# A change to a kernel

A Trainium2 kernel in raw Bass for eight cores. Each change is traced through the code before it is run; then its result is given, and at the end why.

## The inputs

From the reference program:

~~~python
kernel_name = 'mk_seq_preln_d1_jaxref_1024_e7882f'
def setup_inputs(seed: int = 0):
    np.random.seed(seed)
    _w = jnp.asarray
    def _L0_attn_setup():
        import jax, jax.numpy as jnp
        import numpy as np
        import math
        EMBED_DIM = 1024
        NUM_HEADS = 16
        NUM_KV_HEADS = 16
        DEPTH = 12
        HEAD_DIM = EMBED_DIM // NUM_HEADS // 2
        LAMBDA_INIT = 0.8 - 0.6 * math.exp(-0.3 * DEPTH)
        EPS = 1e-05
        THETA = 0.0001
        def rope(q):
            b, s, h, d = q.shape
            pos = jnp.arange(s, dtype=jnp.float32)[:, None]
            freq = 1.0 / THETA ** (2.0 * jnp.arange(d // 2, dtype=jnp.float32) / d)
            ang = pos * freq
            cos = jnp.cos(ang)[None, :, None, :].astype(q.dtype)
            sin = jnp.sin(ang)[None, :, None, :].astype(q.dtype)
            qr = q.reshape(b, s, h, d // 2, 2)
            q0, q1 = (qr[..., 0], qr[..., 1])
            out = jnp.stack([q0 * cos - q1 * sin, q0 * sin + q1 * cos], axis=-1)
            return out.reshape(q.shape)
        key = jax.random.key(seed)
        ks = jax.random.split(key, 10)
        d = EMBED_DIM
        sd = 1.0 / math.sqrt(d)
        return {'x': jax.random.normal(ks[0], (1, 2048, d), dtype=jnp.float32), 'Wq': jax.random.normal(ks[1], (d, d), dtype=jnp.float32) * sd, 'Wk': jax.random.normal(ks[2], (d, d), dtype=jnp.float32) * sd, 'Wv': jax.random.normal(ks[3], (d, d), dtype=jnp.float32) * sd, 'Wo': jax.random.normal(ks[4], (d, d), dtype=jnp.float32) * sd, 'lambda_q1': jax.random.normal(ks[5], (HEAD_DIM,), dtype=jnp.float32) * 0.1, 'lambda_k1': jax.random.normal(ks[6], (HEAD_DIM,), dtype=jnp.float32) * 0.1, 'lambda_q2': jax.random.normal(ks[7], (HEAD_DIM,), dtype=jnp.float32) * 0.1, 'lambda_k2': jax.random.normal(ks[8], (HEAD_DIM,), dtype=jnp.float32) * 0.1, 'subln_g': jnp.ones((2 * HEAD_DIM,), dtype=jnp.float32)}
    _L0_attn_in = _L0_attn_setup()
    def _L0_ffn_setup():
        import jax, jax.numpy as jnp
        import numpy as np
        B, S, D, E = (4, 4096, 1024, 8)
        key = jax.random.key(seed)
        ks = jax.random.split(key, 6)
        scale = 1.0 / np.sqrt(D)
        return {'tokens': jax.random.normal(ks[0], (B, S, D), dtype=jnp.float32), 'gate_w': jax.random.normal(ks[1], (D, E), dtype=jnp.float32) * scale, 'w0': jax.random.normal(ks[2], (D, D), dtype=jnp.float32) * scale, 'b0': jax.random.normal(ks[3], (D,), dtype=jnp.float32) * 0.01, 'w1': jax.random.normal(ks[4], (D, D), dtype=jnp.float32) * scale, 'b1': jax.random.normal(ks[5], (D,), dtype=jnp.float32) * 0.01}
    _L0_ffn_in = _L0_ffn_setup()
    _d = {
        "L0_attn_x": _L0_attn_in["x"],
        "L0_attn_Wq": _L0_attn_in["Wq"],
        "L0_attn_Wk": _L0_attn_in["Wk"],
        "L0_attn_Wv": _L0_attn_in["Wv"],
        "L0_attn_Wo": _L0_attn_in["Wo"],
        "L0_attn_lambda_q1": _L0_attn_in["lambda_q1"],
        "L0_attn_lambda_k1": _L0_attn_in["lambda_k1"],
        "L0_attn_lambda_q2": _L0_attn_in["lambda_q2"],
        "L0_attn_lambda_k2": _L0_attn_in["lambda_k2"],
        "L0_attn_subln_g": _L0_attn_in["subln_g"],
        "L0_ffn_gate_w": _L0_ffn_in["gate_w"],
        "L0_ffn_w0": _L0_ffn_in["w0"],
        "L0_ffn_b0": _L0_ffn_in["b0"],
        "L0_ffn_w1": _L0_ffn_in["w1"],
        "L0_ffn_b1": _L0_ffn_in["b1"],
    }
    _x0 = _d["L0_attn_x"]
    _d["L0_attn_x"] = jax.random.normal(jax.random.fold_in(jax.random.key(seed), 1), (4, 4096, 1024), dtype=_x0.dtype)
    del _x0
    return _d
~~~

## The kernel

This version passes the check below. Parts that the changes do not touch are left out, as marked.

~~~python
import numpy as np
import ml_dtypes
import concourse.bass as bass
import concourse.mybir as mybir
from concourse.bass_utils import run_bass_kernel_spmd
from contextlib import ExitStack
F32 = mybir.dt.float32
BF16 = mybir.dt.bfloat16
I32 = mybir.dt.int32
AF = mybir.ActivationFunctionType
ALU = mybir.AluOpType
AX = mybir.AxisListType
B, S, D = 4, 4096, 1024
QT = 2048
NT = 32
NCH = 8
LAMBDA_INIT = 0.8 - 0.6 * float(np.exp(-3.6))
EPS = 1e-5
SCALE = float(1.0 / np.sqrt(32.0))
NU = 32
US = 2 * NT
NTL = NU * US
RING = 12
GROUP = 4
XB = 8
BURSTS = (2, 4, 7)
CUTS = (0, 3, 6, NCH)
NORM_STEP = 25
ROOT_STEP = 20
ROOT_BITS = float(0x5F3759DF)
class Count:
    def __init__(self):
        self.n = 0
    def up(self, by=1):
        self.n += by
        return self.n
def unit_order():
    order = [(p, qc) for p in range(4) for qc in range(3)]
    order += [(p, qc) for qc in range(2) for p in (4, 5)]
    order += [(p, qc) for qc in range(2) for p in (6, 7)]
    order += [(p, 2) for p in range(4, 8)]
    order += [(p, 3) for p in range(8)]
    return order
ORDER = unit_order()
FRESH = [u == 0 or ORDER[u][0] != ORDER[u - 1][0] for u in range(32)]
TAIL_AT = (19 * 8, 19 * 8 + 34, 19 * 8 + 68)
CHUNK_AT = {19: 0, 23: 1, 27: 2}
def unit(u):
    return ORDER[u]
def load_number(u):
    return sum(FRESH[:u + 1]) - 1
def last_unit(n):
    return max(u for u in range(NU) if load_number(u) == n)
def key_seq(u, m):
    return 2 * load_number(u) + m
def key_end(ks):
    return (2 * last_unit(ks // 2) + ks % 2 + 1) * NT
def value_seq(u):
    return load_number(u)
def value_end(vs):
    return (2 * last_unit(vs) + 2) * NT
def chunk_stored(qc, b, u):
    return 16 * sum(1 for v in range(u + 1) if ORDER[v][1] == qc and v % 2 == b)
def norm_of(u):
    if u < 15 and u % 5 in (1, 2, 3):
        return (u // 5 + 1, u % 5 - 1)
    return None
def side_of(u, k):
    g = 8 * u + k
# ... lines 70 to 79 left out
    return ()
def burst_of(u, ls):
    slot, r = ls // 8, ls % 8
    places = (3, 4, 7) if slot == 3 and norm_of(u) else BURSTS
    return (slot, places.index(r)) if u < NU and r in places else (None, None)
def tail_slot(u, k):
    for c in range(3):
        if 0 <= 8 * u + k - TAIL_AT[c] < 34:
            return c, 8 * u + k - TAIL_AT[c]
    return None, None
def tail_of(c, s):
    if s < 8:
# ... lines 92 to 101 left out
    return ()
def part_of(u, ls):
    slot, b = burst_of(u, ls)
    labels = side_of(u, slot) if slot is not None else ()
    if len(labels) == 1:
        return labels[0], CUTS[b], CUTS[b + 1]
    if len(labels) == 2:
        c, s = tail_slot(u, slot)
        n = 3 * (s - 9) + b
        if n < 16:
# ... lines 112 to 114 left out
            return ("g", c, t), 4 * n - 8, 4 * n - 4
    return None, 0, 0
def value_order():
    values, sums, k, g = [], [], 0, 0
    for i in range(NTL + US):
        u, ls = i // US, i % US
        busy = part_of(u, ls)[0]
        due, group = [], None
        if not busy and g < NTL // GROUP and i >= GROUP * g + GROUP + 1:
            group = g
# ... lines 125 to 134 left out
def last_labels():
    order = []
    for t in range(4):
        order += [("e", 3, 0, t, 0), ("e", 3, 0, t, 1)]
        if t < 3:
            order.append(("g", 3, t))
        if t == 2:
            order.append(("g", 3, 3))
    return order + [("e", 3, 1, t, h) for t in range(4) for h in range(2)]
LAST = last_labels()
LAST_OUT = [("wo", 3, t, h) for t in range(4) for h in range(2)]
def use_numbers():
    use, rot = {}, {}
    def add(label):
        use[label] = len(use)
        if label[0] in "kq" and label[-1] == 1:
            rot[label[:3]] = len(rot)
# ... lines 152 to 167 left out
    first = len(use)
    for u in range(NU + 1):
        for ls in range(US):
            if ls == NORM_STEP and norm_of(u):
                add(("n",) + norm_of(u))
            label, lo, hi = part_of(u, ls)
            if label and lo == 0:
                add(label)
# ... lines 176 to 179 left out
USE, ROT, FIRST_MAIN, FIRST_END = use_numbers()
VALUES, SUMS = value_order()
def stored_all(kind, q, b):
    return 32 * sum(1 for k, r in ROT.items() if k[:2] == (kind, q) and r % 2 == b)
def square_set(q, ev):
    if q == 0:
        return ((0, None), (0, ("n", 0, 0)), (1, None))[ev]
    return ((0, ("n", 0, 1) if q == 1 else ("n", q - 1, 2)),
            (1, ("n", 0, 2) if q == 1 else ("n", q - 1, 1)),
            (0, ("n", q, 0)))[ev]
def build_program():
    nc = bass.Bass("TRN2", target_bir_lowering=False)
    def din(name, shape, dt=F32):
        return nc.dram_tensor(name, shape, dt, kind="ExternalInput").ap()
    def dint(name, shape, dt=BF16):
        return nc.dram_tensor(name, shape, dt, kind="Internal").ap()
# ... lines 196 to 205 left out
    gvec_d = din("gvec", [128, 1])
    lamv_d = din("lamv", [1, 128])
    cos_d = din("cosT", [128, S], BF16)
    sin_d = din("sinT", [128, S], BF16)
    identb_d = din("identb", [128, 128], BF16)
    identf_d = din("identf", [128, 128])
    ones32_d = din("ones32", [128, 32], BF16)
    blk8_d = din("blk8", [128, 32], BF16)
    out_d = nc.dram_tensor("out", [QT, D], F32, kind="ExternalOutput").ap()
    K_s = dint("K_s", [4, 2, 128, S])
    Q_s = dint("Q_s", [4, 2, 128, QT])
    V_s = dint("V_s", [8, 128, NT * 128])
    M_s = dint("M_s", [4, 8, 512])
    attn_s = dint("attn_s", [D, QT])
    st = ExitStack()
    def sem(name):
        return st.enter_context(nc.semaphore(name))
    def sb(scope, name, shape, dt):
        return scope.enter_context(nc.sbuf_tensor(name, shape, dt))
    def ps(scope, name, shape, dt):
        return scope.enter_context(nc.psum_tensor(name, shape, dt))
    s_cst = sem("s_cst")
    s_idb = sem("s_idb")
    s_lam = sem("s_lam")
    s_tab = [sem(f"s_tab{i}") for i in range(4)]
    s_wk = sem("s_wk")
    s_wq = sem("s_wq")
    s_wv = sem("s_wv")
    s_xld = [sem(f"s_xld{i}") for i in range(XB)]
    s_var = sem("s_var")
    s_lnl = sem("s_lnl")
    s_rstd = sem("s_rstd")
    s_nmr = sem("s_nmr")
    s_h = sem("s_h")
    s_tr = sem("s_tr")
    s_ht = sem("s_ht")
    s_pu = sem("s_pu")
    s_pe = sem("s_pe")
    s_re = sem("s_re")
    s_rt = sem("s_rt")
    s_sqt = sem("s_sqt")
    s_sqv = sem("s_sqv")
    s_kst = [[sem(f"s_kst{q}_{b}") for b in range(2)] for q in range(4)]
    s_qst = [[sem(f"s_qst{q}_{b}") for b in range(2)] for q in range(4)]
    s_vst = [[sem(f"s_vst{q}_{b}") for b in range(2)] for q in range(4)]
    s_mp = sem("s_mp")
    s_ml = sem("s_ml")
    s_ms = sem("s_ms")
    s_mr = sem("s_mr")
    s_mst = sem("s_mst")
    s_kz = sem("s_kz")
    s_kld = [sem(f"s_kld{i}") for i in range(3)]
    s_qld = [sem(f"s_qld{i}") for i in range(3)]
    s_vld = [sem(f"s_vld{i}") for i in range(2)]
    s_smm = sem("s_smm")
    s_se = sem("s_se")
    s_satt = sem("s_satt")
    s_zb = sem("s_zb")
    s_xy = sem("s_xy")
    s_zf = sem("s_zf")
    s_can = sem("s_can")
    s_ast = [[sem(f"s_ast{i}_{b}") for b in range(2)] for i in range(4)]
    s_w2 = sem("s_w2")
    s_atl = sem("s_atl")
    s_x1l = [sem(f"s_x1l{i}") for i in range(4)]
    s_r2 = sem("s_r2")
    s_h2 = sem("s_h2")
    s_h2t = sem("s_h2t")
    s_g1 = sem("s_g1")
    s_g2 = sem("s_g2")
    s_ge = sem("s_ge")
    s_sil = sem("s_sil")
    s_y = sem("s_y")
    s_tt = sem("s_tt")
    s_te = sem("s_te")
    s_fin = [sem(f"s_fin{i}") for i in range(4)]
    s_out = [sem(f"s_out{i}") for i in range(4)]
    s_dv = sem("s_dv")
    identb = sb(st, "identb_s", [128, 128], BF16)
    identf = sb(st, "identf_s", [128, 128], F32)
    ones32 = sb(st, "ones32_s", [128, 32], BF16)
    blk8 = sb(st, "blk8_s", [128, 32], BF16)
    ones8 = sb(st, "ones8", [8, 512], BF16)
    gvec = sb(st, "gvec_s", [128, 1], F32)
    gg = sb(st, "gg_s", [128, 1], F32)
    lamv = sb(st, "lamv_s", [128, 128], F32)
    lamp = sb(st, "lamp", [128, 64], F32)
    lamr = sb(st, "lamr", [128, 8], F32)
    lamneg = sb(st, "lamneg", [128, 1], F32)
    mx = sb(st, "mx", [32, 16], F32)
    red = sb(st, "red", [128, 1], F32)
    mv = sb(st, "mv", [128, 16], F32)
    bst = sb(st, "bst", [128, 24], F32)
    rst = sb(st, "rst", [128, 16], F32)
    rsp = sb(st, "rsp", [128, 32], F32)
    Kb = [sb(st, f"Kb{i}", [128, S], BF16) for i in range(3)]
    xvs = ExitStack()
    xb = [sb(xvs, f"xb{i}", [128, D], F32) for i in range(4)]
    xvs.close()
    Vb = [sb(st, f"Vb{i}", [128, NT * 128], BF16) for i in range(2)]
    Qb = [[sb(st, f"Qb{i}_{m}", [128, 512], BF16) for m in range(2)] for i in range(3)]
    xs = sb(st, "xs", [128, 512], F32)
    asum = sb(st, "asum", [128, 512], F32)
    zt = sb(st, "zt", [128, 512], F32)
    zp = sb(st, "zp", [128, 16], F32)
    zr = sb(st, "zr", [64, 16], F32)
    zq = sb(st, "zq", [128, 16], F32)
    zm = sb(st, "zm", [128, 16], F32)
    zl = sb(st, "zl", [128, 16], F32)
    zi = sb(st, "zi", [128, 16], F32)
    zrep = zt
    hbs = ExitStack()
    hb = [sb(hbs, f"hb{i}", [128, D], BF16) for i in range(2)]
    hbs.close()
    t1 = [sb(st, f"t1_{i}", [128, 512], F32) for i in range(2)]
    anbuf = [sb(st, f"anbuf{i}", [128, 512], BF16) for i in range(2)]
    pts = ExitStack()
    pt = sb(pts, "pt", [128, RING * 1024], BF16)
    pts.close()
    xbs = ExitStack()
    xb += [sb(xbs, f"xb{i}", [128, D], F32) for i in range(4, XB)]
    xbs.close()
    hold = ExitStack()
    sb(hold, "ring_space", [128, RING * 1024], BF16)
    p1 = ExitStack()
    hT = sb(p1, "hT", [128, NCH * S], BF16)
    cosT = sb(p1, "cos_s", [128, S], BF16)
    sinT = sb(p1, "sin_s", [128, S], BF16)
    wk = sb(p1, "wk_s", [128, NCH * 256], BF16)
    wq = sb(p1, "wq_s", [128, NCH * 256], BF16)
    wv = sb(p1, "wv_s", [128, NCH * 256], BF16)
    tec = sb(p1, "tec", [128, 512], F32)
    tes = sb(p1, "tes", [128, 512], F32)
    tos = sb(p1, "tos", [128, 512], F32)
# ... lines 340 to 380 left out
    PRO_BANKS = (psP, psX, psY, psZ, pr[0], pr[1])
    OUT_BANKS = (psX, psY, psZ, psP, pn[0], pn[1], pn[2], pn[3])
    END_BANKS = (psZ, psP, pn[0], pn[1], pn[2], pn[3])
    def bank_of(label):
        k = USE[label]
        if k < FIRST_MAIN:
            return PRO_BANKS[k % 6]
        if k < FIRST_END:
            return psP
        if label in LAST_OUT:
            return OUT_BANKS[LAST_OUT.index(label)]
        return END_BANKS[LAST.index(label) % 6]
    def taken_before(label):
        k = USE[label]
        if k < FIRST_MAIN:
            return max(k - 5, 0)
        if k < FIRST_END:
            return k
        n = LAST.index(label)
        return USE[LAST_OUT[2 + n] if n < 6 else LAST[n - 6]] + 1
    def tanh_of(c, e, t):
        return h2[t % 2] if c < 3 or t < 2 else h2f[t % 2]
    hT_v = hT.rearrange("p (c t) -> p c t", c=NCH)
    attn_v = attn_s.rearrange("(g p) t -> p g t", p=128)
    def sync_program(sp):
        def load_tile(t):
            if t >= XB:
                sp.wait_ge(s_h, t - XB + 1)
            sp.dma_start(out=xb[t % XB][:, :], in_=x_d[t * 128:(t + 1) * 128, :]
                         ).then_inc(s_xld[t % XB], 16)
# ... lines 411 to 442 left out
        def load_values(u):
            vs, p = value_seq(u), unit(u)[0]
            for i in range(2):
                sp.wait_ge(s_vst[p // 2][i], 128)
            if vs >= 2:
                sp.wait_ge(s_satt, value_end(vs - 2))
            sp.dma_start(out=Vb[vs % 2][:, :], in_=V_s[p, :, :]).then_inc(s_vld[vs % 2], 16)
# ... lines 450 to 465 left out
        def load_shifts(u):
            p = unit(u)[0]
            q, b = p // 2, u % 3
            sp.wait_ge(s_mst, 16 * (q + 1))
            for m in range(2):
                for hd in range(2):
                    m8 = 4 * (p % 2) + 2 * hd + m
                    sp.dma_start(out=Qb[b][m][64 * hd + 32:64 * hd + 33, :],
                                 in_=M_s[q, m8:m8 + 1, :]).then_inc(s_qld[b], 16)
        def load_chunk(c):
            n = NCH if c < 3 else NCH - 1
            for b in range(2):
                sp.wait_ge(s_ast[c][b], chunk_stored(c, b, NU - 1 if c < 3 else NU - 2))
            if c == 0:
                sp.wait_ge(s_w2, 16)
# ... lines 481 to 484 left out
            for t in range(4):
# ... lines 486 to 488 left out
                sp.dma_start(out=x1[t][:, :], in_=x_d[r:r + 128, :]).then_inc(s_x1l[t], 16)
        for u in range(NU):
            new = FRESH[u]
            if new:
# ... lines 493 to 510 left out
    def tensor_program(te):
        te.wait_ge(s_idb, 16)
        def open_use(label):
            if taken_before(label) > 0:
                te.wait_ge(s_pe, taken_before(label))
            return bank_of(label)
# ... lines 517 to 538 left out
        def norms(q, ev):
            bank = open_use(("n", q, ev))
            sq = (sqA, sqB)[square_set(q, ev)[0]]
            c0 = 4 if ev == 1 else 0
            te.wait_ge(s_sqv, ROT[("q", q, 3) if ev == 2 else ("k", q, c0 + 3)] + 1)
            for j in range(4):
                mm = te.matmul(bank[32 * j:32 * j + 32, :], blk8[:, :], sq[j][:, :],
                               start=True, stop=True, tile_position=(0, 32 * j),
                               skip_group_check=True)
            mm.then_inc(s_pu, 1)
# ... lines 549 to 624 left out
        def out_proj(label, lo, hi):
            _, c, t, h = label
            bank = open_use(label) if lo == 0 else bank_of(label)
            if lo == 0:
                te.wait_ge(s_w2, 16 * 6)
                te.wait_ge(s_atl, 16 * (c + 1))
            for cc in range(lo, hi):
                mm = te.matmul(bank[:, :], attT[:, cc * 512 + t * 128:cc * 512 + t * 128 + 128],
                               wo[:, cc * D + h * 512:cc * D + h * 512 + 512],
                               start=(cc == 0), stop=(cc == NCH - 1), skip_group_check=True)
            if hi == NCH:
                mm.then_inc(s_pu, 1)
        def turn_h2(label, lo, hi):
            _, c, t, a = label
            bank = open_use(label) if lo == 0 else bank_of(label)
            if lo == 0:
                te.wait_ge(s_h2, 4 * c + t + 1)
            for j in range(lo // 2, hi // 2):
                f = (4 * a + j) * 128
                mm = te.transpose(bank[:, j * 128:j * 128 + 128], h2[t % 2][:, f:f + 128], identf[:, :])
            if hi == NCH:
                mm.then_inc(s_pu, 1)
# ... lines 647 to 659 left out
        def expert(label, lo, hi):
            _, c, e, t, h = label
            bank = open_use(label) if lo == 0 else bank_of(label)
            if lo == 0:
                te.wait_ge(s_h2t, 8 * c + 2 * t + 2)
            for cc in range(lo, hi):
                mm = te.matmul(bank[:, :], h2T[t][:, cc * 128:cc * 128 + 128],
                               wT[e][:, cc * D + h * 512:cc * D + h * 512 + 512],
                               start=(cc == 0), stop=(cc == NCH - 1), skip_group_check=True)
            if hi == NCH:
                mm.then_inc(s_pu, 1)
        def side(label, lo, hi):
            kind = label[0]
            if kind in "kqv":
                project(label, lo, hi)
            elif kind == "wo":
                out_proj(label, lo, hi)
            elif kind == "t":
                turn_h2(label, lo, hi)
            elif kind == "g":
                gate(label, lo, hi)
            else:
                expert(label, lo, hi)
        for i in range(NTL + US):
            u, ls = i // US, i % US
            if i < NTL:
                score_tile(i)
            if SUMS[i] is not None:
                sum_tiles(SUMS[i])
            for k in VALUES[i]:
                value_tile(k)
            if u < NU and ls == NORM_STEP and norm_of(u):
                norms(norm_of(u)[0], norm_of(u)[1])
            label, lo, hi = part_of(u, ls)
            if label:
                side(label, lo, hi)
        def last_proj(t, h, lo, hi):
            bank = bank_of(("wo", 3, t, h))
            for cc in range(lo, hi):
                mm = te.matmul(bank[:, :], attT[:, cc * 512 + t * 128:cc * 512 + t * 128 + 128],
                               wo[:, cc * D + h * 512:cc * D + h * 512 + 512],
                               start=(cc == 0), stop=(cc == NCH - 1), skip_group_check=True)
            return mm
# ... lines 703 to 719 left out
        last_proj(1, 1, 0, NCH - 1)
        te.wait_ge(s_zf, 2 * NU)
        last_proj(1, 0, 0, NCH - 1)
        te.wait_ge(s_xy, 2 * NU)
        last_proj(0, 0, 0, NCH - 1)
        last_proj(0, 1, 0, NCH - 1)
        te.wait_ge(s_can, NU)
        for t in range(4):
            for h in range(2):
# ... lines 729 to 735 left out
    def vector_program(ve):
        dv = Count()
        def step(inst):
            inst.then_inc(s_dv, 1)
            ve.wait_ge(s_dv, dv.up())
        def inverse_root(y, x, a):
            step(ve.tensor_scalar(y.bitcast(I32), x.bitcast(I32), -0.5, ROOT_BITS, op0=ALU.mult,
                                  op1=ALU.add))
            for _ in range(3):
                step(ve.scalar_tensor_tensor(a, y, -0.5, y, op0=ALU.mult, op1=ALU.mult))
                step(ve.tensor_tensor(a, a, x, op=ALU.mult))
                step(ve.scalar_tensor_tensor(y, a, 1.5, y, op0=ALU.add, op1=ALU.mult))
        ve.memset(ones8[:, :], 1.0)
        def lambda_products():
            ve.wait_ge(s_cst, 80)
            ve.tensor_scalar(gg[:, :], gvec[:, :], float(1.0 - LAMBDA_INIT), None, op0=ALU.mult)
            ve.tensor_tensor(lamp[:, 0:32], lamv[:, 0:32], lamv[:, 32:64], op=ALU.mult)
            step(ve.tensor_tensor(lamp[:, 32:64], lamv[:, 64:96], lamv[:, 96:128], op=ALU.mult))
            ve.reduce_sum(lamr[:, 0:1], lamp[:, 0:32], axis=AX.X)
            ve.reduce_sum(lamr[:, 1:2], lamp[:, 32:64], axis=AX.X).then_inc(s_lam, 1)
        def lambda_weight():
            ve.wait_ge(s_lam, 2)
            step(ve.tensor_tensor(lamr[:, 4:5], lamr[:, 2:3], lamr[:, 3:4], op=ALU.subtract))
            step(ve.tensor_scalar(lamneg[:, :], lamr[:, 4:5], float(LAMBDA_INIT), -1.0, op0=ALU.add,
                                  op1=ALU.mult))
        def stats(t):
            a, o = t % XB, 2 * (t % XB)
            b0 = 12 * (t % 2)
            ve.wait_ge(s_xld[a], 16 * (t // XB + 1))
            ve.bn_stats(bst[:, b0:b0 + 6], xb[a][:, 0:512])
            step(ve.bn_stats(bst[:, b0 + 6:b0 + 12], xb[a][:, 512:1024]))
            step(ve.bn_aggr(mv[:, o:o + 2], bst[:, b0:b0 + 12]))
            ve.tensor_scalar(rsp[:, a:a + 1], mv[:, o + 1:o + 2], float(EPS), None, op0=ALU.add
                             ).then_inc(s_var, 1)
        def shift(t):
            a, o = t % XB, 2 * (t % XB)
            ve.wait_ge(s_rstd, t + 1)
            ve.tensor_scalar(rsp[:, 16 + a:17 + a], mv[:, o:o + 1], rsp[:, 8 + a:9 + a], -1.0,
                             op0=ALU.mult, op1=ALU.mult).then_inc(s_nmr, 1)
        def rotate(label):
# ... lines 776 to 790 left out
        def keep_values(label):
            _, q, vt = label
            ve.wait_ge(s_pu, USE[label] + 1)
            if vt >= 2:
                ve.wait_ge(s_vst[q][vt % 2], 16 * (vt // 2))
            elif q >= 1:
                ve.wait_ge(s_vst[q - 1][vt % 2], 128)
            ve.tensor_copy(vst[vt % 2][:, :], bank_of(label)[:, :]).then_inc(s_pe, 1)
        def largest(q, ev):
            label = ("n", q, ev)
            ve.wait_ge(s_pu, USE[label] + 1)
            ve.reduce_max(red[:, :], bank_of(label)[:, :], axis=AX.X).then_inc(s_pe, 1)
            ve.wait_ge(s_pe, USE[label] + 1)
            for j in range(4):
                i = ve.tensor_copy(mx[:, 4 * ev + j:4 * ev + j + 1], red[32 * j:32 * j + 32, :])
            step(i)
        def shift_product():
            ve.reduce_max(mx[:, 12:13], mx[:, 0:8], axis=AX.X)
            step(ve.reduce_max(mx[:, 13:14], mx[:, 8:12], axis=AX.X))
            ve.tensor_tensor(mx[:, 14:15], mx[:, 12:13], mx[:, 13:14], op=ALU.mult).then_inc(s_mp, 1)
        def shift_row(q):
            ve.wait_ge(s_ms, q + 1)
            if q >= 1:
                ve.wait_ge(s_mst, 16 * q)
            ve.tensor_scalar(mrow[:, :], ones8[:, :], mx[0:8, 15:16], -1.0, op0=ALU.mult,
                             op1=ALU.mult).then_inc(s_mr, 1)
        for t in range(3):
            stats(t)
        shift(0)
        for t in range(NT + 5):
            if t + 1 < NT:
                shift(t + 1)
            if t + 3 < NT:
                stats(t + 3)
            if t == 3:
                lambda_products()
            if t == 6:
                lambda_weight()
            c, part = (t - 1) // 4 - 1, (t - 1) % 4
            if c < 0:
                continue
            if part == 0:
                rotate(("k", 0, c, 0))
                rotate(("k", 0, c, 1))
            elif part == 1 and c < 4:
                rotate(("q", 0, c, 0))
                rotate(("q", 0, c, 1))
            elif part >= 2:
                keep_values(("v", 0, 2 * c + part - 2))
            if c == 4 and part == 1:
                largest(0, 0)
                largest(0, 2)
        largest(0, 1)
        shift_product()
        shift_row(0)
        def take_sums(n):
            if n % 2 == 0 and n >= 2:
                ve.wait_ge(s_can, n // 2)
            ve.wait_ge(s_zb, (n + 1) * NT // GROUP)
            ve.transpose(zt[:, :], psZ[:, :]).then_inc(s_zf, 1)
            ve.wait_ge(s_zf, n + 1)
        def take_values(n):
            ve.wait_ge(s_satt, (n + 1) * NT)
            step(ve.tensor_copy(xs[:, :], psX[:, :]))
            ve.tensor_tensor(asum[:, :], xs[:, :], psY[:, :], op=ALU.add).then_inc(s_xy, 1)
        def invert():
            zt3 = zt.rearrange("p (b r) -> p b r", r=32)
            step(ve.tensor_tensor(zr[0:64, :], zt3[0:64, :, 0], zt3[64:128, :, 0], op=ALU.add))
            step(ve.reciprocal(zr[0:64, :], zr[0:64, :]))
            for part in range(4):
                h0 = 32 * (part // 2)
                i = ve.tensor_copy(zq[32 * part:32 * part + 32, :], zr[h0:h0 + 32, :])
            step(i)
        def spread(small):
            step(ve.transpose(zrep.rearrange("p (b r) -> p b r", r=32)[:, :, :],
                              small[:, :].unsqueeze(2).to_broadcast([128, 16, 32])))
        def first_map(u):
            ve.wait_ge(s_xy, 2 * u + 1)
            step(ve.tensor_tensor(t1[u % 2][:, :], asum[:, :], zrep[:, :], op=ALU.mult))
        def second_map(u):
            ve.wait_ge(s_xy, 2 * u + 2)
            step(ve.tensor_tensor(xs[:, :], asum[:, :], zrep[:, :], op=ALU.mult))
            step(ve.scalar_tensor_tensor(t1[u % 2][:, :], xs[:, :], lamneg[:, 0:1], t1[u % 2][:, :],
                                         op0=ALU.mult, op1=ALU.add))
        def turn_squares(u):
            step(ve.tensor_tensor(xs[:, :], t1[u % 2][:, :], t1[u % 2][:, :], op=ALU.mult))
            step(ve.transpose(zt[:, :], xs[:, :]))
        def mean_square():
            step(ve.reduce_sum(zp[:, :], zt.rearrange("p (b r) -> p b r", r=32)[:, :, :], axis=AX.X))
            for g in range(4):
                h0 = 64 * (g // 2)
                step(ve.tensor_tensor(zm[32 * g:32 * g + 32, :], zp[h0:h0 + 32, :],
                                      zp[h0 + 32:h0 + 64, :], op=ALU.add))
            step(ve.tensor_scalar(zm[:, :], zm[:, :], 1.0 / 64, float(EPS), op0=ALU.mult, op1=ALU.add))
        def finish_unit(u):
            spread(zi)
            if u >= 2:
                p, qc = unit(u - 2)
                ve.wait_ge(s_ast[qc][u % 2], chunk_stored(qc, u % 2, u - 2))
            dst = anbuf[u % 2][:, :]
            if u == NU - 1:
                ve.wait_ge(s_pu, USE[("wo", 2, 3, 1)] + 1)
                dst = attT[:, (NCH - 1) * 512:NCH * 512]
            ve.scalar_tensor_tensor(dst, t1[u % 2][:, :], gg[:, 0:1], zrep[:, :],
                                    op0=ALU.mult, op1=ALU.mult).then_inc(s_can, 1)
        def add_residual(label):
            _, c, t, h = label
            ve.wait_ge(s_pu, USE[label] + 1)
            ve.wait_ge(s_x1l[t], 16 * (c + 1))
            ve.tensor_tensor(x1[t][:, h * 512:h * 512 + 512], bank_of(label)[:, :],
                             x1[t][:, h * 512:h * 512 + 512], op=ALU.add).then_inc(s_pe, 1)
        def keep_turned(label):
            _, c, t, a = label
            ve.wait_ge(s_pu, USE[label] + 1)
            if 4 * c + t >= 2:
                ve.wait_ge(s_h2t, 2 * (4 * c + t - 2) + a + 1)
            ve.tensor_copy(h2f[t % 2][:, a * 512:a * 512 + 512], bank_of(label)[:, :]
                           ).then_inc(s_pe, 1)
        def keep_logits(label):
            _, c, t = label
            ve.wait_ge(s_pu, USE[label] + 1)
            ve.tensor_copy(lg[:, 8 * t:8 * t + 8], bank_of(label)[:, 0:8]).then_inc(s_pe, 1)
        def keep_expert(label):
            _, c, e, t, h = label
            ve.wait_ge(s_pu, USE[label] + 1)
            if e == 0 and c >= 1 and h == 0:
                ve.wait_ge(s_out[t], 16 * c)
            if e == 1:
                ve.wait_ge(s_y, 8 * c + t + 1)
            ve.tensor_tensor(zb[t][:, h * 512:h * 512 + 512], bank_of(label)[:, :],
                             bbc[e][:, h * 512:h * 512 + 512], op=ALU.add).then_inc(s_pe, 1)
        def take(label):
            kind = label[0]
            if kind in "kq":
                rotate(label)
            elif kind == "v":
                keep_values(label)
            elif kind == "wo":
                add_residual(label)
            elif kind == "t":
                keep_turned(label)
            elif kind == "g":
                keep_logits(label)
            else:
                keep_expert(label)
        def stats2(c, t):
            ve.wait_ge(s_pe, USE[("wo", c, t, 1)] + 1)
            ve.bn_stats(bst[:, 0:6], x1[t][:, 0:512])
            step(ve.bn_stats(bst[:, 6:12], x1[t][:, 512:1024]))
            step(ve.bn_aggr(mv[:, 2 * t:2 * t + 2], bst[:, 0:12]))
            if t == 3:
                step(ve.tensor_scalar(rst[:, 0:4], mv[:, 0:8].rearrange("p (t k) -> p t k", k=2)[:, :, 1],
                                      float(EPS), None, op0=ALU.add))
                inverse_root(rst[:, 4:8], rst[:, 0:4], rst[:, 8:12])
        def normalize2(c, t):
            if 4 * c + t >= 2:
                ct = (c, t - 2) if t >= 2 else (c - 1, t + 2)
                ve.wait_ge(s_pu, USE[("t", ct[0], ct[1], 1)] + 1)
            ve.tensor_scalar(h2[t % 2][:, :], x1[t][:, :], mv[:, 2 * t:2 * t + 1], rst[:, 4 + t:5 + t],
                             op0=ALU.subtract, op1=ALU.mult).then_inc(s_h2, 1)
        def first_choice(c):
# ... lines 952 to 967 left out
        def gate_factors(c):
            ve.wait_ge(s_ge, 2 * c + 2)
            step(ve.reduce_sum(gs[:, 20:24], lgd.rearrange("p (t e) -> p t e", e=8)[:, :, :], axis=AX.X))
            step(ve.reciprocal(gs[:, 24:28], gs[:, 20:24]))
            ve.scalar_tensor_tensor(gs[:, 32:36], gs[:, 4:8], 0.5, gs[:, 24:28], op0=ALU.mult,
                                    op1=ALU.mult)
            step(ve.tensor_tensor(gs[:, 28:32], gs[:, 12:16], gs[:, 40:44], op=ALU.mult))
            step(ve.scalar_tensor_tensor(gs[:, 36:40], gs[:, 28:32], 0.5, gs[:, 24:28], op0=ALU.mult,
                                         op1=ALU.mult))
        def mix(c, e, t):
            ve.wait_ge(s_sil, 8 * c + 4 * e + t + 1)
            step(ve.scalar_tensor_tensor(zb[t][:, :], tanh_of(c, e, t)[:, :], 1.0, zb[t][:, :],
                                         op0=ALU.add, op1=ALU.mult))
        def add_expert(c, e, t):
            dst = (x1[t], zb[t])[e]
            ve.scalar_tensor_tensor(dst[:, :], zb[t][:, :], gs[:, 32 + 4 * e + t:33 + 4 * e + t],
                                    x1[t][:, :], op0=ALU.mult, op1=ALU.add).then_inc(s_y, 1)
        def after(c, s):
            if s < 8 and s % 2 == 1:
                stats2(c, s // 2)
            if s == 8:
                normalize2(c, 0)
                normalize2(c, 1)
            if s in (9, 11):
                normalize2(c, (s - 5) // 2)
            if s == 15:
                first_choice(c)
            if s in (17, 19, 21, 23):
                mix(c, 0, (s - 17) // 2)
            if s == 18:
                gate_factors(c)
                add_expert(c, 0, 0)
            if s in (19, 21, 23):
                add_expert(c, 0, (s - 17) // 2)
            if s in (26, 28, 30, 32):
                mix(c, 1, (s - 26) // 2)
                add_expert(c, 1, (s - 26) // 2)
        for i in range(NTL + US):
            u, ls = i // US, i % US
            if ls == 1 and u >= 1:
                take_sums(2 * u - 1)
            if ls == 33 and u < NU:
                take_sums(2 * u)
            if ls == 3 and u >= 1:
                take_values(2 * u - 1)
            if ls == 35 and u < NU:
                take_values(2 * u)
            label, lo, hi = part_of(u, ls)
            if label and hi == NCH:
                take(label)
            slot, b = burst_of(u, ls)
            if b == 2 and tail_slot(u, slot)[0] is not None:
                after(*tail_slot(u, slot))
            if (ls == 8 and u >= 1) or (ls == 40 and u < NU):
                invert()
                spread(zq)
            if ls == 8 and u >= 1:
                second_map(u - 1)
            if ls == 16 and u >= 1:
                turn_squares(u - 1)
                mean_square()
            if ls == ROOT_STEP and u >= 1:
                inverse_root(zi[:, :], zm[:, :], zl[:, :])
            if ls == 40 and u < NU:
                first_map(u)
            if u < NU and ls == NORM_STEP and norm_of(u):
                largest(norm_of(u)[0], norm_of(u)[1])
                if norm_of(u)[1] == 2:
                    shift_product()
            if ls == 28 and u >= 1:
                finish_unit(u - 1)
            if ls == 31 and u < NU and norm_of(u) and norm_of(u)[1] == 2:
                shift_row(norm_of(u)[0])
        def stats_last(t):
            ve.wait_ge(s_pe, USE[("wo", 3, t, 1)] + 1)
            ve.bn_stats(bst[:, 0:6], x1[t][:, 0:512])
            step(ve.bn_stats(bst[:, 6:12], x1[t][:, 512:1024]))
            step(ve.bn_aggr(mv[:, 2 * t:2 * t + 2], bst[:, 0:12]))
            step(ve.tensor_scalar(rst[:, t:t + 1], mv[:, 2 * t + 1:2 * t + 2], float(EPS), None,
                                  op0=ALU.add))
            inverse_root(rst[:, 4 + t:5 + t], rst[:, t:t + 1], rst[:, 8 + t:9 + t])
            ve.tensor_scalar(rst[:, 12 + t:13 + t], mv[:, 2 * t:2 * t + 1], rst[:, 4 + t:5 + t], -1.0,
                             op0=ALU.mult, op1=ALU.mult).then_inc(s_r2, 1)
        def add_half(t, h):
            ve.wait_ge(s_sil, 28 + 2 * t + h + 1)
            f = slice(h * 512, h * 512 + 512)
            step(ve.scalar_tensor_tensor(zb[t][:, f], tanh_of(3, 1, t)[:, f], 1.0, zb[t][:, f],
                                         op0=ALU.add, op1=ALU.mult))
            ve.scalar_tensor_tensor(zb[t][:, f], zb[t][:, f], gs[:, 36 + t:37 + t], x1[t][:, f],
                                    op0=ALU.mult, op1=ALU.add).then_inc(s_y, 1)
        for t in range(4):
            take(("wo", 3, t, 0))
            take(("wo", 3, t, 1))
            stats_last(t)
        for label in LAST:
            take(label)
            if label == ("g", 3, 3):
                first_choice(3)
            if label == ("e", 3, 0, 3, 1):
                gate_factors(3)
                for t in range(2):
                    mix(3, 0, t)
                    add_expert(3, 0, t)
            if label[0] == "e" and label[2] == 1:
                t, h = label[3], label[4]
                if h == 0 and t >= 1:
                    add_half(t - 1, 1)
                if h == 1:
                    if t < 2:
                        mix(3, 0, t + 2)
                        add_expert(3, 0, t + 2)
                    add_half(t, 0)
        add_half(3, 1)
    def scalar_program(sc):
        def lambda_exps():
            sc.wait_ge(s_lam, 1)
            sc.activation(lamr[:, 2:3], lamr[:, 0:1], AF.Exp)
            sc.activation(lamr[:, 3:4], lamr[:, 1:2], AF.Exp).then_inc(s_lam, 1)
        def rstd(t):
            a = t % XB
            sc.wait_ge(s_var, t + 1)
            sc.activation(rsp[:, 24 + a:25 + a], rsp[:, a:a + 1], AF.Ln).then_inc(s_lnl, 1)
            sc.wait_ge(s_lnl, t + 1)
            sc.activation(rsp[:, 8 + a:9 + a], rsp[:, 24 + a:25 + a], AF.Exp, scale=-0.5
                          ).then_inc(s_rstd, 1)
        def normalize(t):
            a, b = t % XB, t % 2
            sc.wait_ge(s_nmr, t + 1)
            if t >= 2:
                sc.wait_ge(s_tr, t - 1)
            sc.activation(hb[b][:, :], xb[a][:, :], AF.Identity, bias=rsp[:, 16 + a:17 + a],
                          scale=rsp[:, 8 + a:9 + a]).then_inc(s_h, 1)
        def keep_turned(t):
            sc.wait_ge(s_tr, t + 1)
            sc.copy(hT_v[:, :, t * 128:(t + 1) * 128],
                    trb[t % 2].rearrange("p (c f) -> p c f", c=NCH)[:, :, :]).then_inc(s_ht, 1)
        rstd(0)
        rstd(1)
        for t in range(NT):
            normalize(t)
            if t >= 1:
                keep_turned(t - 1)
            if t + 2 < NT:
                rstd(t + 2)
            if t == 5:
                lambda_exps()
        keep_turned(NT - 1)
        def shift_root(q):
            sc.wait_ge(s_mp, q + 1)
            sc.activation(mx[:, 14:15], mx[:, 14:15], AF.Ln).then_inc(s_ml, 1)
            sc.wait_ge(s_ml, q + 1)
            sc.activation(mx[:, 15:16], mx[:, 14:15], AF.Exp, scale=0.5).then_inc(s_ms, 1)
        def gate_exp(c):
            sc.wait_ge(s_g1, c + 1)
            sc.activation(lgd[:, :], lgd[:, :], AF.Exp).then_inc(s_ge, 1)
            sc.wait_ge(s_g2, c + 1)
            sc.activation(gs[:, 40:44], gs[:, 16:20], AF.Exp).then_inc(s_ge, 1)
        def tanh_half(c, e, t):
            sc.wait_ge(s_pe, USE[("e", c, e, t, 1)] + 1)
            if c == 3:
                sc.wait_ge(s_h2t, 32)
            elif e == 0 and t < 2:
                sc.wait_ge(s_pu, USE[("t", c, t + 2, 1)] + 1)
            else:
                sc.wait_ge(s_y, 8 * c + 4 * e + t - 1)
            sc.activation(tanh_of(c, e, t)[:, :], zb[t][:, :], AF.Tanh, scale=0.5).then_inc(s_sil, 1)
        def between(c, s):
            if s == 16:
                gate_exp(c)
            if s in (17, 19, 21, 23):
                tanh_half(c, 0, (s - 17) // 2)
            if s in (26, 28, 30, 32):
                tanh_half(c, 1, (s - 26) // 2)
        shift_root(0)
        sc.wait_ge(s_pe, FIRST_MAIN)
        for i in range(NTL + US):
            u, ls = i // US, i % US
            p, r = i % 2, i % RING
            if i < NTL:
                sc.wait_ge(s_smm, i + 1)
                if i >= RING and (i - RING) % GROUP == 0:
                    sc.wait_ge(s_zb, (i - RING) // GROUP + 1)
                    sc.wait_ge(s_satt, i - RING + GROUP)
                sc.activation(pt[:, r * 1024:r * 1024 + 1024], psS[:, p * 1024:p * 1024 + 1024],
                              AF.Exp, scale=SCALE).then_inc(s_se, 1)
            if ls == 29 and u < NU and norm_of(u) and norm_of(u)[1] == 2:
                shift_root(norm_of(u)[0])
            slot, b = burst_of(u, ls)
            if b == 1 and tail_slot(u, slot)[0] is not None:
                between(*tail_slot(u, slot))
        def normalize_last(t):
            sc.wait_ge(s_r2, t + 1)
            if t < 2:
                sc.wait_ge(s_y, 20 + t + 3)
            else:
                sc.wait_ge(s_tt, 2 * (t - 2) + 2)
            sc.activation(h2[t % 2][:, :], x1[t][:, :], AF.Identity, bias=rst[:, 12 + t:13 + t],
                          scale=rst[:, 4 + t:5 + t]).then_inc(s_h2, 1)
        def keep_last(t):
            for a, bank in ((0, psX), (1, psY)):
                sc.wait_ge(s_tt, 2 * t + a + 1)
                sc.wait_ge(s_h2t, 2 * (12 + t - 2) + a + 1)
                sc.copy(h2f[t % 2][:, a * 512:a * 512 + 512], bank[:, :]).then_inc(s_te, 1)
        def tanh_last(t, h):
            f = slice(h * 512, h * 512 + 512)
            sc.wait_ge(s_pe, USE[("e", 3, 1, t, h)] + 1)
            sc.wait_ge(s_y, (25, 26, 27, 30)[t])
            sc.activation(tanh_of(3, 1, t)[:, f], zb[t][:, f], AF.Tanh, scale=0.5).then_inc(s_sil, 1)
        for t in range(4):
            normalize_last(t)
            keep_last(t)
        gate_exp(3)
        for t in range(4):
            tanh_half(3, 0, t)
        for t in range(4):
            for h in range(2):
                tanh_last(t, h)
    def gpsimd_program(gp):
        def load_weight(kind, q):
            dst, src, done = {"k": (wk, wk_d, s_wk), "q": (wq, wq_d, s_wq), "v": (wv, wv_d, s_wv)}[kind]
            if q >= 1:
                last = {"k": ("k", q - 1, 7, 1), "q": ("q", q - 1, 3, 1), "v": ("v", q - 1, 15)}
                gp.wait_ge(s_pu, USE[last[kind]] + 1)
            gp.dma_start(out=dst.rearrange("p (c f) -> p c f", c=NCH)[:, :, :],
                         in_=src.rearrange("(c p) f -> p c f", p=128)[:, :, q * 256:q * 256 + 256]
                         ).then_inc(done, 16)
        for kind in "kqv":
            load_weight(kind, 0)
        for b in range(3):
            gp.memset(Kb[b][:, :], 1.0)
            for m in range(2):
                i = gp.memset(Qb[b][m][:, :], 0.0)
        i.then_inc(s_kz, 1)
        stored = [None, None]
        def rotate(kind, q, c):
            r = ROT[(kind, q, c)]
            b = r % 2
            done = (s_kst if kind == "k" else s_qst)[q][b]
            gp.wait_ge(s_pe, USE[(kind, q, c, 1)] + 1)
            if stored[b] is not None:
                gp.wait_ge(stored[b][0], stored[b][1])
            gp.tensor_tensor(Est[b][:, :], tec[:, :], tos[:, :], op=ALU.subtract).then_inc(s_re, 1)
            gp.tensor_tensor(Ost[b][:, :], tes[:, :], toc[:, :], op=ALU.add).then_inc(s_rt, 1)
            gp.wait_ge(s_re, r + 1)
            gp.wait_ge(s_rt, r + 1)
            dram = K_s if kind == "k" else Q_s
            for e, src in ((0, Est[b]), (1, Ost[b])):
                gp.dma_start(out=dram[q, e, :, c * 512:c * 512 + 512], in_=src[:, :]
                             ).then_inc(done, 16)
            n = stored[b][1] if stored[b] is not None and stored[b][0] is done else 0
            stored[b] = (done, n + 32)
            ev = 2 if kind == "q" else c // 4
            if c % 4 == 0 and square_set(q, ev)[1]:
                gp.wait_ge(s_pu, USE[square_set(q, ev)[1]] + 1)
            sq = (sqA, sqB)[square_set(q, ev)[0]][c % 4]
            gp.tensor_tensor(sqe[:, :], Est[b][:, :], Est[b][:, :], op=ALU.mult)
            gp.tensor_tensor(sqo[:, :], Ost[b][:, :], Ost[b][:, :], op=ALU.mult).then_inc(s_sqt, 1)
            gp.wait_ge(s_sqt, r + 1)
            gp.tensor_tensor(sq[:, :], sqe[:, :], sqo[:, :], op=ALU.add).then_inc(s_sqv, 1)
            gp.wait_ge(s_sqv, r + 1)
        def store_values(q, vt):
            b = vt % 2
            gp.wait_ge(s_pe, USE[("v", q, vt)] + 1)
            gp.dma_start(out=V_s.rearrange("r p f -> p r f")[:, 2 * q:2 * q + 2, vt * 256:vt * 256 + 256],
                         in_=vst[b].rearrange("p (r f) -> p r f", r=2)[:, :, :]
                         ).then_inc(s_vst[q][b], 16)
        def store_row(q):
            gp.wait_ge(s_mr, q + 1)
            gp.dma_start(out=M_s[q, :, :], in_=mrow[:, :]).then_inc(s_mst, 16)
        for c in range(NCH):
            rotate("k", 0, c)
            if c < 4:
# ... lines 1240 to 1245 left out
        def store_unit(u):
            p, qc = unit(u)
            gp.wait_ge(s_can, u + 1)
            gp.dma_start(out=attn_s[p * 128:(p + 1) * 128, qc * 512:qc * 512 + 512],
                         in_=anbuf[u % 2][:, :]).then_inc(s_ast[qc][u % 2], 16)
# ... lines 1251 to 1264 left out
        def cast_turned(c, t, a):
            if c < 3:
                gp.wait_ge(s_pe, USE[("t", c, t, a)] + 1)
            else:
                gp.wait_ge(s_te, 2 * t + a + 1)
            if c >= 1 and a == 0:
                gp.wait_ge(s_pu, USE[("e", c - 1, 1, t, 1)] + 1)
            gp.tensor_copy(h2T[t][:, a * 512:a * 512 + 512], h2f[t % 2][:, a * 512:a * 512 + 512]
                           ).then_inc(s_h2t, 1)
        def store_out(c, t):
            r = c * 512 + t * 128
            gp.wait_ge(s_y, 8 * c + 4 + t + 1)
            gp.dma_start(out=out_d[r:r + 128, :], in_=zb[t][:, :]).then_inc(s_out[t], 16)
        for u in range(NU + 1):
            for slot in range(8):
                for label in side_of(u, slot) if u < NU else ():
                    if label[0] in "kq" and label[3] == 1:
                        rotate(label[0], label[1], label[2])
                    if label[0] == "v":
                        store_values(label[1], label[2])
                    if label[0] == "t":
                        cast_turned(label[1], label[2], label[3])
                if slot == 3 and 1 <= u < NU:
                    store_unit(u - 1)
                if slot == 4 and u < NU and norm_of(u) and norm_of(u)[1] == 2:
                    store_row(norm_of(u)[0])
                c, s = tail_slot(u, slot)
# ... lines 1292 to 1303 left out
        def _(sync):
            sync_program(sync)
        @block.tensor
        def _(tensor):
            tensor_program(tensor)
        @block.vector
        def _(vector):
            vector_program(vector)
        @block.scalar
        def _(scalar):
            scalar_program(scalar)
        @block.gpsimd
        def _(gpsimd):
            gpsimd_program(gpsimd)
    st.close()
    return nc
def _rope_tables():
    d = 32
    e = (2.0 * np.arange(d // 2, dtype=np.float32) / np.float32(d)).astype(np.float32)
    freq = (np.float32(1.0) / (np.float32(0.0001) ** e)).astype(np.float32)
    pos = np.arange(S, dtype=np.float32)[:, None]
    ang = (pos * freq[None, :]).astype(np.float32)
    return np.cos(ang).astype(np.float32), np.sin(ang).astype(np.float32)
def _quads(w):
    v = w.reshape(D, 4, 8, 16, 2).transpose(0, 1, 4, 2, 3)
    return np.ascontiguousarray(v.reshape(D, D))
_NC_CACHE = {}
def kernel(L0_attn_x, L0_attn_Wq, L0_attn_Wk, L0_attn_Wv, L0_attn_Wo,
           L0_attn_lambda_q1, L0_attn_lambda_k1, L0_attn_lambda_q2, L0_attn_lambda_k2,
           L0_attn_subln_g, L0_ffn_gate_w, L0_ffn_w0, L0_ffn_b0, L0_ffn_w1, L0_ffn_b1):
    def f32(a):
        return np.ascontiguousarray(np.asarray(a, dtype=np.float32))
# ... lines 1336 to 1340 left out
    shared = {
# ... lines 1342 to 1345 left out
        "gvec": np.tile(f32(L0_attn_subln_g), 2).reshape(128, 1), "lamv": lamv,
        "identb": ident.astype(ml_dtypes.bfloat16), "identf": ident,
        "ones32": np.ones((128, 32), dtype=np.float32).astype(ml_dtypes.bfloat16),
        "blk8": np.tile(np.kron(np.eye(8, dtype=np.float32), np.ones((16, 1), dtype=np.float32)),
# ... lines 1350 to 1355 left out
    for core in range(8):
# ... lines 1357 to 1361 left out
        m["cosT"] = np.ascontiguousarray(np.tile(cosT[order].T, (8, 1))).astype(ml_dtypes.bfloat16)
        m["sinT"] = np.ascontiguousarray(np.tile(sinT[order].T, (8, 1))).astype(ml_dtypes.bfloat16)
# ... lines 1364 to 1366 left out
    for core in range(8):
# ... lines 1368 to 1371 left out
~~~

## The check

Each version is built for the chip and then run in the instruction-level simulator with its race detector on. The run must end, and the outputs must be finite and agree with the reference within bounds. A version can fail by a data race, a semaphore race, a deadlock, NaN or inf, wrong values, a read of memory that it has not written, or a refusal by the build. The simulator fills memory that was never written with NaN and refuses most reads of bytes that still belong to an earlier tile. The race detector takes semaphore waits and drains, with what follows from them, as order. Queue order serves between TensorE's matmuls and transposes, except in the row-tile case below; on another engine it does not order a compute instruction's write after an earlier compute instruction's read, whatever the distance. It also counts as data races, when nothing orders them, two engines on one PSUM bank and 32-partition quadrant, reads included; two matmuls from different row tiles of one tiling mode into one bank and quadrant; and two Pool instructions in which different Q7 cores both read or both write the same 16 partitions, the cores being counted from each operand's start partition. A wait on an engine's compute instruction covers its earlier compute instructions. Most reads of SBUF or PSUM bytes last written under another tensor's name are refused, padding included.

## Change 1, to the kernel above

~~~diff
--- before.py
+++ after.py
@@ -263,11 +263,16 @@
     s_zb = sem("s_zb")
     s_xy = sem("s_xy")
     s_zf = sem("s_zf")
+    s_cu = sem("s_cu")
+    s_cl = sem("s_cl")
+    s_cr = sem("s_cr")
     s_can = sem("s_can")
     s_ast = [[sem(f"s_ast{i}_{b}") for b in range(2)] for i in range(4)]
     s_w2 = sem("s_w2")
     s_atl = sem("s_atl")
     s_x1l = [sem(f"s_x1l{i}") for i in range(4)]
+    s_v2 = sem("s_v2")
+    s_l2 = sem("s_l2")
     s_r2 = sem("s_r2")
     s_h2 = sem("s_h2")
     s_h2t = sem("s_h2t")
@@ -276,6 +281,7 @@
     s_ge = sem("s_ge")
     s_sil = sem("s_sil")
     s_y = sem("s_y")
+    s_nm = sem("s_nm")
     s_tt = sem("s_tt")
     s_te = sem("s_te")
     s_fin = [sem(f"s_fin{i}") for i in range(4)]
@@ -875,14 +881,20 @@
         def turn_squares(u):
             step(ve.tensor_tensor(xs[:, :], t1[u % 2][:, :], t1[u % 2][:, :], op=ALU.mult))
             step(ve.transpose(zt[:, :], xs[:, :]))
-        def mean_square():
+        def mean_square(u):
             step(ve.reduce_sum(zp[:, :], zt.rearrange("p (b r) -> p b r", r=32)[:, :, :], axis=AX.X))
             for g in range(4):
                 h0 = 64 * (g // 2)
                 step(ve.tensor_tensor(zm[32 * g:32 * g + 32, :], zp[h0:h0 + 32, :],
                                       zp[h0 + 32:h0 + 64, :], op=ALU.add))
-            step(ve.tensor_scalar(zm[:, :], zm[:, :], 1.0 / 64, float(EPS), op0=ALU.mult, op1=ALU.add))
+            i = ve.tensor_scalar(zm[:, :], zm[:, :], 1.0 / 64, float(EPS), op0=ALU.mult, op1=ALU.add)
+            if u < NU - 1:
+                step(i)
+            else:
+                i.then_inc(s_cu, 1)
         def finish_unit(u):
+            if u == NU - 1:
+                ve.wait_ge(s_cr, 1)
             spread(zi)
             if u >= 2:
                 p, qc = unit(u - 2)
@@ -1025,8 +1037,8 @@
                 second_map(u - 1)
             if ls == 16 and u >= 1:
                 turn_squares(u - 1)
-                mean_square()
-            if ls == ROOT_STEP and u >= 1:
+                mean_square(u - 1)
+            if ls == ROOT_STEP and 1 <= u < NU:
                 inverse_root(zi[:, :], zm[:, :], zl[:, :])
             if ls == 40 and u < NU:
                 first_map(u)
@@ -1043,11 +1055,8 @@
             ve.bn_stats(bst[:, 0:6], x1[t][:, 0:512])
             step(ve.bn_stats(bst[:, 6:12], x1[t][:, 512:1024]))
             step(ve.bn_aggr(mv[:, 2 * t:2 * t + 2], bst[:, 0:12]))
-            step(ve.tensor_scalar(rst[:, t:t + 1], mv[:, 2 * t + 1:2 * t + 2], float(EPS), None,
-                                  op0=ALU.add))
-            inverse_root(rst[:, 4 + t:5 + t], rst[:, t:t + 1], rst[:, 8 + t:9 + t])
-            ve.tensor_scalar(rst[:, 12 + t:13 + t], mv[:, 2 * t:2 * t + 1], rst[:, 4 + t:5 + t], -1.0,
-                             op0=ALU.mult, op1=ALU.mult).then_inc(s_r2, 1)
+            ve.tensor_scalar(rst[:, t:t + 1], mv[:, 2 * t + 1:2 * t + 2], float(EPS), None, op0=ALU.add
+                             ).then_inc(s_v2, 1)
         def add_half(t, h):
             ve.wait_ge(s_sil, 28 + 2 * t + h + 1)
             f = slice(h * 512, h * 512 + 512)
@@ -1117,6 +1126,12 @@
             sc.activation(mx[:, 14:15], mx[:, 14:15], AF.Ln).then_inc(s_ml, 1)
             sc.wait_ge(s_ml, q + 1)
             sc.activation(mx[:, 15:16], mx[:, 14:15], AF.Exp, scale=0.5).then_inc(s_ms, 1)
+        def last_root():
+            sc.activation(lamr[0:8, 6:7], ones8[:, 0:1], AF.Ln)
+            sc.wait_ge(s_cu, 1)
+            sc.activation(zl[:, :], zm[:, :], AF.Ln).then_inc(s_cl, 1)
+            sc.wait_ge(s_cl, 1)
+            sc.activation(zi[:, :], zl[:, :], AF.Exp, scale=-0.5).then_inc(s_cr, 1)
         def gate_exp(c):
             sc.wait_ge(s_g1, c + 1)
             sc.activation(lgd[:, :], lgd[:, :], AF.Exp).then_inc(s_ge, 1)
@@ -1156,7 +1171,18 @@
             if b == 1 and tail_slot(u, slot)[0] is not None:
                 between(*tail_slot(u, slot))
         def normalize_last(t):
+            sc.wait_ge(s_v2, t + 1)
+            sc.activation(rst[:, 8 + t:9 + t], rst[:, t:t + 1], AF.Ln).then_inc(s_l2, 1)
+            sc.activation(mv[:, 8 + t:9 + t], mv[:, 2 * t:2 * t + 1], AF.Identity, scale=-1.0
+                          ).then_inc(s_nm, 1)
+            sc.wait_ge(s_l2, t + 1)
+            sc.activation(rst[:, 4 + t:5 + t], rst[:, 8 + t:9 + t], AF.Exp, scale=-0.5
+                          ).then_inc(s_r2, 1)
             sc.wait_ge(s_r2, t + 1)
+            sc.wait_ge(s_nm, 2 * t + 1)
+            sc.activation(rst[:, 12 + t:13 + t], mv[:, 8 + t:9 + t], AF.Identity,
+                          scale=rst[:, 4 + t:5 + t]).then_inc(s_nm, 1)
+            sc.wait_ge(s_nm, 2 * t + 2)
             if t < 2:
                 sc.wait_ge(s_y, 20 + t + 3)
             else:
@@ -1173,9 +1199,11 @@
             sc.wait_ge(s_pe, USE[("e", 3, 1, t, h)] + 1)
             sc.wait_ge(s_y, (25, 26, 27, 30)[t])
             sc.activation(tanh_of(3, 1, t)[:, f], zb[t][:, f], AF.Tanh, scale=0.5).then_inc(s_sil, 1)
+        last_root()
         for t in range(4):
             normalize_last(t)
             keep_last(t)
+        sc.activation(lamr[0:8, 7:8], ones8[:, 0:1], AF.Tanh)
         gate_exp(3)
         for t in range(4):
             tanh_half(3, 0, t)
~~~

### Trace

1. Hunks in order.
 - Semaphores: `s_cu`, `s_cl`, `s_cr`, `s_v2`, `s_l2`, `s_nm` are created.
 - `mean_square(u)`: for u = 31 the final write of `zm` increments `s_cu` in place of the `step`.
 - `finish_unit(31)`: waits `s_cr` ≥ 1 before `spread(zi)`.
 - Vector loop: passes `u - 1`; `inverse_root(zi, zm, zl)` is skipped at u = 32.
 - `stats_last(t)`: keeps the `rst[:, t]` write, now incrementing `s_v2`; the root and the `rst[:, 12 + t]` product leave Vector.
 - Scalar: `last_root` is new, touching `lamr` column 6, `ones8`, `zm`, `zl`, `zi`.
 - `normalize_last(t)`: Ln, Identity, Exp and Identity over `rst` columns t, 8+t, 4+t, 12+t and `mv` columns 2t, 8+t.
 - Tail: `last_root()` is called first, and a Tanh into `lamr[0:8, 7:8]` precedes `gate_exp(3)`.

2. Semaphore stock. The printed list holds about 109 before the change and 115 after. Six more should fit in the 256 on the core, of which some are reserved. No SBUF or PSUM tensor is added.

3. Which trip gives `s_cu`? The call is at `ls == 16 and u >= 1` with `mean_square(u - 1)`. At u = 1 the argument is 0 and `step(i)` runs; at u = 31 it is 30, still `step`. At u = 32 it is 31 = NU − 1, so `i.then_inc(s_cu, 1)` runs once. In the else branch neither `s_dv` nor `dv.up()` moves, so the `s_dv` count stays in step.

4. Can a Vector instruction use `zm` before it lands? After ls = 16 of u = 32 nothing is taken, since `burst_of` needs `u < NU`; the root at ls = 20 is skipped by `1 <= u < NU`. The next Vector work is `finish_unit(31)` at ls = 28, which opens with `ve.wait_ge(s_cr, 1)`. That increment follows Scalar's wait on `s_cu`, so the `zm` write has completed.

5. `last_root` accesses. `ones8[:, 0:1]` was written by `ve.memset(ones8[:, :], 1.0)`, which has no increment of its own. Scalar has waited on later Vector increments, such as `s_nmr` in `normalize`, and a wait on an engine's compute instruction covers its earlier compute instructions. The value is 1.0, so Ln gives 0: finite. `lamr` columns 6 and 7 are written nowhere else; the printed lambda code uses 0 to 4. Input and output are both eight partitions from 0.

6. `zl` and `zi`. The last Vector use of `zl` is `inverse_root` at u = 31, ls = 20, every instruction of it stepped. The last earlier read of `zi` is `spread(zi)` in `finish_unit(30)` at u = 31, ls = 28, also stepped. Both precede the `s_cu` instruction, so Scalar's writes come after them. Within Scalar, Ln writes `zl`, `sc.wait_ge(s_cl, 1)` follows, then Exp reads it.
 The values: `zm` has all four 32-partition groups written in the g loop, then 1/64 and EPS are applied, so every element is positive. exp(−0.5·ln) is its inverse root, the form that `rstd` already uses.

7. Does `last_root` close a cycle? Scalar's loop has no `score` work for i ≥ 2048, and the remaining conditions need u < 32, so Scalar arrives once all 2048 Exp tiles are issued. `s_cu` needs `take_sums(63)`, `take_values(63)`, `invert` and `second_map(31)`, whose waits are `s_zb`, `s_satt`, `s_xy` and `s_can` 31: Tensor and Vector progress over tiles already produced. `finish_unit(31)` then needs `s_cr`, and `USE[("wo", 2, 3, 1)]`, which belongs to chunk 2 and precedes `LAST`. `s_can` 32 releases Tensor's final slices. Nothing in that chain waits on `normalize_last`, so the chain runs forward.

8. `stats_last`, with its removed steps. Gone are the step on `rst[:, t]` and the ten in `inverse_root`. Does a later write need them? `bst` is rewritten by `stats_last(t + 1)`, whose hazard is the `bn_aggr` read, still stepped. The unstepped `tensor_scalar` reads `mv[:, 2t+1]`, which is not written again, and writes `rst[:, t]`, which no later Vector line writes. `x1[t]` is read by two `bn_stats`, and the step on the second covers both. The old values of `rst[:, 0:4]` were consumed in `stats2(2, 3)` by stepped work.
 `first_choice` is partly left out; its visible neighbours leave `rst` alone, and the stepped `bn_aggr(3)` still precedes it, so reads before that are retired.

9. `normalize_last(0)` by hand. `s_v2` ≥ 1: Ln reads `rst[:, 0]`, writes `rst[:, 8]`, and `s_l2` becomes 1. Identity with scale −1 reads `mv[:, 0]`, writes `mv[:, 8]`, and `s_nm` becomes 1. Wait `s_l2` ≥ 1; Exp writes `rst[:, 4]`, `s_r2` = 1. Waits `s_r2` ≥ 1 and `s_nm` ≥ 1; Identity writes `rst[:, 12]` = −mean·rstd, `s_nm` = 2. Wait 2; the large Identity reads both as pointer operands.
 At t = 2 the thresholds are `s_v2` 3, `s_l2` 3, `s_nm` 5 and 6, `s_r2` 3. At t = 3 they are 4, 4, 7 and 8, 4. Each equals the increments issued so far, all from one engine, so no wait can be met by a different increment among the printed lines.

10. Column clashes. Scalar writes `mv` 8 to 11 while Vector may be writing `mv` 2t+2 and 2t+3, at most column 7: disjoint bytes. Columns 8 to 15 were last used in the prologue by `stats` and `shift`, long covered. Could `rst[:, 4 + t]` still be read by `normalize2(2, t)`? That Vector instruction comes before the `s_v2` one, and the wait covers it. The same holds for the old scratch in `rst[:, 8 + t]`.

11. Does replacing the Vector-owned `s_r2` weaken an order? Earlier it proved that `x1[t]` was complete; `s_v2` comes from the same place, after both `add_residual` halves (`s_pe` wait) and after `bn_stats`. The `h2[t % 2]` reuse still has `s_y` 23 + t for t < 2 and `s_tt` for t ≥ 2. No other printed line waits on `s_r2`; `turn_last` and part of the GpSimd tail are left out, and nothing is assumed of them.

12. Operand legality. All added instructions are ScalarE activations from SBUF to SBUF, with scale immediate or [128,1], within ScalarE's interface. The last Tanh reads `ones8`, giving about 0.76 into an unread column. On table sets, the Trainium skill's ScalarE page says that a load is normally placed before each activation needing one; the interleaving of Ln, Exp and Identity costs time, not correctness.

13. Weighing. No fault emerged. The riskiest new access is Scalar's write of `zi` and its read by `spread(zi)` on Vector; `ve.wait_ge(s_cr, 1)` closes the read, and `sc.wait_ge(s_cu, 1)` closes the write against earlier Vector work. Next is the `rst`/`mv` chain, closed by `s_v2`, `s_l2`, `s_r2` and `s_nm`. The forecast is that the version passes, with some doubt left for unseen lines.

Verdict before the run: it passes the check (chance of passing: 91 in 100).

### Result

The version passed the check. It also gave the right result on a Trainium2 chip.

## Why change 1 passed

A near version failed with a data race:

~~~text
RaceCondition: Single-core race (core 0)
WRITE(zl) without proper synchronization with prior op WRITE(zl) which is Activation instruction #2217, but this WRITE is only synchronized with Activation instructions through #2216.
Prior Instruction I-40319 : ACT Activation out=[dt.float32@zl_set:[[16, 8], [1, 1]]] in=[dt.bfloat16@ones8_set:[[512, 8], [1, 1]], 0, 1, 0] func=ActivationFunctionType.Ln 
Current Instruction I-40321 : ACT Activation out=[dt.float32@zl_set:[[16, 128], [1, 16]]] in=[dt.float32@zm_set:[[16, 128], [1, 16]], 0, 1, 0] func=ActivationFunctionType.Ln  update:S[s_cl]++1
~~~

From that version to this one:

~~~diff
--- before.py
+++ after.py
@@ -1128,5 +1128,5 @@
             sc.activation(mx[:, 15:16], mx[:, 14:15], AF.Exp, scale=0.5).then_inc(s_ms, 1)
         def last_root():
-            sc.activation(zl[0:8, 0:1], ones8[:, 0:1], AF.Ln)
+            sc.activation(lamr[0:8, 6:7], ones8[:, 0:1], AF.Ln)
             sc.wait_ge(s_cu, 1)
             sc.activation(zl[:, :], zm[:, :], AF.Ln).then_inc(s_cl, 1)
@@ -1204,5 +1204,5 @@
             normalize_last(t)
             keep_last(t)
-        sc.activation(zl[0:8, 0:1], ones8[:, 0:1], AF.Tanh)
+        sc.activation(lamr[0:8, 7:8], ones8[:, 0:1], AF.Tanh)
         gate_exp(3)
         for t in range(4):
~~~

The easiest place to break is the warm-up at the head of `last_root`, which has no increment: its output bytes must not be touched again without an order. It writes `lamr[0:8, 6:7]`, while the printed lambda code uses `lamr` columns 0 to 4 and the later Tanh has column 7, so no write follows on its bytes.

The near version aimed the same Ln at `zl[0:8, 0:1]`. The message pairs I-40319, that Ln, with I-40321, `sc.activation(zl[:, :], zm[:, :], AF.Ln)`: the second rewrites eight partitions of column 0, yet is synchronized only through Activation #2216, while the warm-up is #2217. The line between them, `sc.wait_ge(s_cu, 1)`, waits for a Vector increment and proves nothing about the warm-up.

The deciding rule comes from the message: two ScalarE writes to the same bytes need an order beyond the queue. What the near version does on a chip is not shown.

The real chain is kept by `sc.wait_ge(s_cu, 1)`, `sc.wait_ge(s_cl, 1)` and `ve.wait_ge(s_cr, 1)`. In `normalize_last`, the waits on `s_v2`, `s_l2`, `s_r2` and `s_nm` precede each dependent read.

The trace in hindsight. Step 5 decided it: `lamr` columns 6 and 7 are "written nowhere else".

Step 7 is false in "whose waits are `s_zb`, `s_satt`, `s_xy` and `s_can` 31": 63 is odd, so `take_sums(63)` skips the `s_can` wait; `take_sums(62)`, at u = 31, makes it.

Step 9 is false in "Each equals the increments issued so far": `stats_last` waits for no Scalar increment, so `s_v2` may already be 4 when Scalar waits for 1.

Both conclusions survive. Steps 8 and 11 could not read the left-out lines of `first_choice`, `turn_last` and the GpSimd tail; the pass settles those doubts for this version.

To carry over. When adding a throwaway ScalarE activation with no increment, check that no later instruction writes its output bytes without a wait that covers it or an explicit drain; a wait on another engine's increment that does not follow from it is no cover.
